# A change to a kernel

A Trainium2 kernel in Tile for eight cores. Each change is traced through the code before it is run; then its result is given, and at the end why.

## The inputs

From the reference program:

~~~python
kernel_name = 'mk_prb_d2_jaxref_r4_b72f57'
~~~

The reference program's inputs, by name, type and shape, before any split over the cores:

~~~text
L0_attn_x: bfloat16 [4, 512, 512]
L0_attn_Wq: bfloat16 [512, 512]
L0_attn_bq: bfloat16 [512]
L0_attn_Wk: bfloat16 [512, 128]
L0_attn_bk: bfloat16 [128]
L0_attn_Wv: bfloat16 [512, 128]
L0_attn_bv: bfloat16 [128]
L0_attn_Wo: bfloat16 [128, 512]
L0_attn_bo: bfloat16 [512]
L0_ffn_w_gate: bfloat16 [512, 8]
L0_ffn_w1: bfloat16 [8, 512, 1024]
L0_ffn_w3: bfloat16 [8, 512, 1024]
L0_ffn_w2: bfloat16 [8, 1024, 512]
L1_attn_w_qkv: bfloat16 [512, 1536]
L1_attn_w_out: bfloat16 [512, 512]
L1_ffn_w_fc: bfloat16 [1280, 512]
L1_ffn_w_proj: bfloat16 [512, 1280]
~~~

## The kernel

This version passes the check below. Parts that the changes do not touch are left out, as marked.

~~~python
# ... lines 1 to 3 stand in the diff
import concourse.bass as bass
from concourse.replica_groups import get_cc_xor_peer_info, get_hbm_peer
OP = mybir.AluOpType
AF = mybir.ActivationFunctionType
AX = mybir.AxisListType
BF = mybir.dt.bfloat16
F32 = mybir.dt.float32
U32 = mybir.dt.uint32
CAP = 96
FT = 266
NEG = -1.0e30
GROUPS = [list(range(8))]
SC = 1.0 / float(np.sqrt(np.float32(32.0)))
def input_shard_spec():
    ab = ("core_a", "core_b")
    e8 = ("core_a", "core_b", "hbm")
    return {
        "L0_attn_x": (ab, None, None),
        "L0_ffn_w1": (e8, None, None),
        "L0_ffn_w3": (e8, None, None),
        "L0_ffn_w2": (e8, None, None),
    }
def _tables():
    bf = ml_dtypes.bfloat16
    i = np.arange(128)
    ident = np.eye(128)
# ... lines 30 to 32 left out
    iota = np.broadcast_to(np.arange(CAP)[None, :], (128, CAP))
    cb = np.concatenate([ident, stri, iota, tri_t], axis=1).astype(bf)
# ... lines 35 to 38 left out
    ft = np.zeros((2, 128, FT), np.float32)
    mt = np.zeros((2, 128, 768), np.float32)
    for h in range(2):
        for t, ti in enumerate((h, 3 - h, 1 - h, 2 + h)):
            ft[h, :, t * 64:(t + 1) * 64] = cs[ti]
        ft[h, :, 256] = h
        ft[h, :, 257] = 1 - h
        ft[h, :, 258:266] = np.arange(8)
        mt[h, :, 128:256] = tri_add
        mt[h, :, 640:768] = tri_add
        if h == 0:
            mt[h, :, 0:128] = NEG
        else:
            mt[h, :, 256:384] = NEG
    return cb, ft, mt.astype(bf)
def kernel(tc, ins, outs):
    nc = tc.nc
    out = outs[0]
    PE, V, S, G, SP = nc.tensor, nc.vector, nc.scalar, nc.gpsimd, nc.sync
    pid = SP.partition_id()
    hb = pid % 2
    cb_np, ft_np, mt_np = _tables()
    cb_d = nc.inline_tensor(cb_np, name="cb_d")
    ft_d = nc.inline_tensor(ft_np, name="ft_d")
    mt_d = nc.inline_tensor(mt_np, name="mt_d")
    def after(dma, first):
        tc.add_manual_dep(dma.ins, first.ins.name,
                          mybir.DependencyInfo(mybir.DependencyClass.Sync, mybir.DependencyReason.DATA),
                          reason="load behind the exchange")
    def order(later, first):
        tc.add_manual_dep(later.ins, first.ins.name,
# ... lines 70 to 129 stand in the diff
        G.memset(spad[:], 0.0)
        onesf = per.tile([128, 128], F32, name="onesf")
        G.memset(onesf[:], 1.0)
        st = per.tile([128, 4, 6], F32, name="st")
        mv = per.tile([128, 4, 2], F32, name="mv")
# ... lines 135 to 153 stand in the diff
                PE.transpose(p[:, c * 128:(c + 1) * 128], x[:, t, c * 128:(c + 1) * 128], ident)
            eng(xT[:, t, 0:4].rearrange("p c n -> p (c n)"), p[:, 0:512])
        pg = mm_ps()
        for c in range(4):
            PE.matmul(pg[:, 0:8], ones[:], wgt[:, c, :], start=c == 0, stop=c == 3)
# ... lines 159 to 166 stand in the diff
            for c in range(4):
                PE.matmul(pg2[:, 8 * t:8 * t + 8], xT[:, t, c, :], wgt[:, c, :], start=c == 0, stop=c == 3)
        lg = per.tile([128, 2, 8], F32, name="lg")
        for t in range(2):
            V.scalar_tensor_tensor(lg[:, t, :], csg[:], nmu[:, t:t + 1], pg2[:, 8 * t:8 * t + 8], OP.mult, OP.add)
            V.tensor_scalar(lg[:, t, :], lg[:, t, :], rstd[:, t:t + 1], None, OP.mult)
        th = per.tile([128, 2, 8], F32, name="th")
        S.activation(th[:], lg[:], AF.Tanh, scale=1.0 / 30.0)
        mx = per.tile([128, 2, 8], F32, name="mx")
        ix = per.tile([128, 2, 8], U32, name="ix")
        ixf = per.tile([128, 2, 2], F32, name="ixf")
        mk = per.tile([128, 2, 8], BF, name="mk")
        m0 = per.tile([128, 2, 8], F32, name="m0")
        for t in range(2):
            V.max_with_indices(mx[:, t, :], ix[:, t, :], th[:, t, :])
        V.tensor_copy(ixf[:], ix[:, :, 0:2])
        for t in range(2):
            V.tensor_scalar(m0[:, t, :], io8, ixf[:, t, 0:1], None, OP.is_equal)
            V.scalar_tensor_tensor(mk[:, t, :], io8, ixf[:, t, 1:2], m0[:, t, :], OP.is_equal, OP.add)
        pp = mm_ps()
        PE.matmul(pp[:, 0:8], stri, mk[:, 0, :], start=True, stop=True)
        PE.matmul(pp[:, 8:16], ones[:], mk[:, 0, :], start=True, stop=False)
# ... lines 189 to 195 stand in the diff
            PE.transpose(p[:, t * 128:(t + 1) * 128], spad[:, t, :], ident)
        V.tensor_copy(xT[:, :, 4, :], p[:, 0:512].rearrange("p (t n) -> p t n", t=4))
        pcs = mm_ps()
        for c in range(4):
            PE.matmul(pcs[:, 0:256], ones[:], wall[:, c, 128:384], start=c == 0, stop=c == 3)
        S.copy(rpad[0:1, 128:384], pcs[0:1, 0:256])
        qk = per.tile([128, 4, 256], F32, name="qk")
        vv = per.tile([128, 4, 128], BF, name="vv")
        def project(t, lo, hi):
            p = mm_ps()
            for c in range(4):
                PE.matmul(p[:, lo:hi], xT[:, t, c, :], wall[:, c, lo:hi], start=c == 0, stop=False)
            PE.matmul(p[:, lo:hi], xT[:, t, 4, :], rpad[:, lo:hi], start=False, stop=True)
            return p
        for t in (2, 3, 0, 1):
            p = project(t, 128, 384)
            S.activation(qk[:, t, 128:256], p[:, 128:256], AF.Copy, scale=rstd[:, t:t + 1])
            S.activation(vv[:, t, :], p[:, 256:384], AF.Copy, scale=rstd[:, t:t + 1])
        posm = per.tile([128, 16], F32, name="posm")
        V.scalar_tensor_tensor(posm[:], pp[:, 0:16], 1.0, mk[:].rearrange("p t e -> p (t e)"), OP.add, OP.mult)
        posb = per.tile([128, 2, 8], BF, name="posb")
        V.tensor_scalar(posb[:].rearrange("p t e -> p (t e)"), posm[:], -1.0, None, OP.add)
        oh = per.tile([128, 2, 8, CAP], BF, name="oh")
        xn = per.tile([128, 2, 512], BF, name="xn")
        for t in range(2):
            V.tensor_scalar(xn[:, t, :], x[:, t, :], mv[:, t, 0:1], rstd[:, t:t + 1], OP.subtract, OP.mult)
        for (t, hf, eng) in ((0, 0, V), (1, 0, V), (0, 1, V), (1, 1, V)):
            es = slice(4 * hf, 4 * hf + 4)
            ohl = eng.tensor_tensor(oh[:, t, es], iota.unsqueeze(1).broadcast_to([128, 4, CAP]),
                              posb[:, t, es].unsqueeze(2).broadcast_to([128, 4, CAP]), OP.is_equal)
        snd = per.tile([128, 8, 4, CAP], BF, name="snd")
        for hf in range(2):
            for c in range(4):
                p = mm_ps()
                for t in range(2):
                    PE.matmul(p[:, 0:4 * CAP], xn[:, t, c * 128:(c + 1) * 128], oh[:, t, 4 * hf:4 * hf + 4, :],
                              start=t == 0, stop=t == 1)
                dst = snd[:, 4 * hf:4 * hf + 4, c, :]
                src = p[:, 0:4 * CAP].rearrange("p (e s) -> p e s", e=4)
                if c % 2 == 0:
                    V.tensor_copy(dst, src)
                else:
                    S.copy(dst, src)
        rx = per.tile([128, 8, 4, CAP], BF, name="rx")
        with tc.collective(replica_groups=GROUPS, shared_outs=[rx[:]], sems=1) as cc:
            (sem,) = cc.sems
            inc = cc.remote_dma_broadcast_einops(rx[:], snd[:], remote_sem=sem, rearrange="R p S c f -> S p R c f")
            cc.wait_inc(sem, inc, acquire=[rx[:]])
        fq = per.tile([128, 4, 4, 2, 32], F32, name="fq", tag="bs")
        with nc.allow_low_precision(reason="folded query weight is a bf16 matmul operand"):
            w5 = wq[:].rearrange("p c (h g d) -> p (c h) g d", h=4, g=4)
            fq4 = fq[:].rearrange("p c h g d -> p (c h) g d")
            G.tensor_tensor(fq4, w5[:, :, 0:2, :], w5[:, :, 2:4, :], OP.add)
            for c in range(4):
                G.tensor_tensor(wall[:, c, 0:128].rearrange("p (h d) -> p h d", h=4), fq[:, c, :, 0, :], fq[:, c, :, 1, :], OP.add)
# ... lines 251 to 263 stand in the diff
        sm = per.tile([128, 2], F32, name="sm")
        for t in range(2):
            S.activation(ex[:, t, :], th[:, t, :], AF.Exp, scale=30.0, bias=nm[:, t:t + 1], accum_out=sm[:, t:t + 1])
        V.reciprocal(sm[:], sm[:])
        V.tensor_scalar(sm[:], sm[:], 0.5, None, OP.mult)
        wg = per.tile([128, 2, 8], F32, name="wg")
# ... lines 270 to 279 stand in the diff
            ta = wk.tile([128, nh, 2, 16], F32, name=f"ta{h0}")
# ... lines 281 to 287 stand in the diff
        nmx = per.tile([128, 8], F32, name="nmx")
        sme = per.tile([128, 2, 4], F32, name="sme")
        pA = per.tile([128, 4, 256], BF, name="pA")
        pB = per.tile([128, 4, 512], BF, name="pB")
        pT = per.tile([128, 4, 6, 128], BF, name="pT")
        ysb = per.tile([128, 2, 128], BF, name="ysb")
# ... lines 294 to 299 stand in the diff
                PE.transpose(p[:, t * 128:(t + 1) * 128], qr[:, t, 0:4, :].rearrange("p h d -> p (h d)"), ident)
            for t in range(4):
                s = 2 + slot[t]
                PE.transpose(p[:, s * 128:(s + 1) * 128], qr[:, t, 4:8, :].rearrange("p h d -> p (h d)"), ident)
            V.tensor_copy(qT[:].rearrange("p t n -> p (t n)"), p[:, 0:256])
            V.tensor_copy(kT[:].rearrange("p t n -> p (t n)"), p[:, 256:768])
            yield
            for t in range(2):
                mask, keys, pr_ = (mka, kTf[:, 128:384], pA) if t == 0 else (mkb, kTf, pB)
                n = 256 if t == 0 else 512
                for hh in range(2):
                    for h in (2 * hh, 2 * hh + 1):
                        o = 4 * t + h
                        p = mm_ps()
                        PE.matmul(p[:, 0:n], ident, mask, start=True, stop=False)
                        PE.matmul(p[:, 0:n], qT[32 * h:32 * h + 32, t, :], keys[32 * h:32 * h + 32, :], start=False, stop=True)
                        V.tensor_reduce(nmx[:, o:o + 1], p[:, 0:n], AX.X, OP.max)
                        V.tensor_scalar(nmx[:, o:o + 1], nmx[:, o:o + 1], -SC, None, OP.mult)
                        S.activation(pr_[:, h, :], p[:, 0:n], AF.Exp, scale=SC, bias=nmx[:, o:o + 1], accum_out=sme[:, t, h:h + 1])
                    yield
            V.reciprocal(sme[:], sme[:])
            for h in range(4):
                p = tr_ps()
                for b in range(2):
                    PE.transpose(p[:, b * 128:(b + 1) * 128], pA[:, h, b * 128:(b + 1) * 128], ident)
                for b in range(4):
                    PE.transpose(p[:, (2 + b) * 128:(3 + b) * 128], pB[:, h, b * 128:(b + 1) * 128], ident)
                if h % 2 == 0:
                    V.tensor_copy(pT[:, h].rearrange("p t n -> p (t n)"), p[:, 0:768])
                else:
                    S.copy(pT[:, h].rearrange("p t n -> p (t n)"), p[:, 0:768])
                if h % 2 == 1:
                    yield
            kt_tile = [3, 2, 0, 1]
            py = mm_ps()
            for t in range(2):
                blocks = [(0, 2), (1, 0)] if t == 0 else [(2 + b, kt_tile[b]) for b in range(4)]
                for h in range(4):
                    for n, (b, kt) in enumerate(blocks):
                        PE.matmul(py[:, t * 128 + h * 32:t * 128 + h * 32 + 32], pT[:, h, b, :], vv[:, kt, h * 32:h * 32 + 32],
                                  start=n == 0, stop=n == len(blocks) - 1)
            V.tensor_tensor(ysb[:].rearrange("p t (h d) -> p (t h) d", h=4), py[:, 0:256].rearrange("p (g d) -> p g d", d=32),
                            sme[:].rearrange("p t h -> p (t h)").unsqueeze(2).broadcast_to([128, 8, 32]), OP.mult)
            yield
            p = tr_ps()
            for t in range(2):
                PE.transpose(p[:, t * 128:(t + 1) * 128], ysb[:, t, :], ident)
            V.tensor_copy(yT[:].rearrange("p t n -> p (t n)"), p[:, 0:256])
            yield
            for t in range(2):
                p = mm_ps()
                PE.matmul(p[:], yT[:, t, :], wo[:], start=True, stop=False)
                PE.matmul(p[:], ones[:], bo[:], start=False, stop=True)
                V.tensor_tensor(xa[:, t, :], p[:], x[:, t, :], OP.add)
            yield
# ... lines 355 to 386 stand in the diff
        ow = per.tile([128, 2, 8, CAP], BF, name="ow")
        owT = per.tile([CAP, 8, 2, 128], BF, name="owT")
        for t in range(2):
            G.tensor_tensor(ow[:, t], oh[:, t], wg[:, t, :].unsqueeze(2).broadcast_to([128, 8, CAP]), OP.mult)
            p = tr_ps()
            for e in range(8):
                PE.transpose(p[0:CAP, e * 128:(e + 1) * 128], ow[:, t, e, :], ident)
            S.copy(owT[:, :, t, :], p[0:CAP, :].rearrange("p (e n) -> p e n", e=8))
        asum = per.tile([128, 2, 4], F32, name="asum")
        for (w, j) in ((wfc, 0), (wpj, 1)):
            wf = w[:].rearrange("p c n -> p (c n)")
            for q in range(4):
                junk = wk.tile([128, 1280], BF, name="junk")
                with nc.allow_low_precision(reason="discarded elementwise output"):
                    S.activation(junk[:], wf[:, q * 1280:(q + 1) * 1280], AF.Abs, accum_out=asum[:, j, q:q + 1])
        am = per.tile([128, 2], F32, name="am")
        thr = per.tile([128, 2], F32, name="thr")
        nthr = per.tile([128, 2], F32, name="nthr")
        fsc = per.tile([128, 1], F32, name="fsc")
        pm = mm_ps()
        PE.matmul(pm[:, 0:8], onesf[:], asum[:].rearrange("p j q -> p (j q)"), start=True, stop=True)
        V.tensor_reduce(am[:], pm[:, 0:8].rearrange("p (j q) -> p j q", j=2), AX.X, OP.add)
        V.tensor_scalar(am[:], am[:], 1.0 / 655360.0, 1e-5, OP.mult, OP.max)
        V.tensor_scalar(thr[:], am[:], 0.7, None, OP.mult)
        V.tensor_scalar(nthr[:], am[:], -0.7, None, OP.mult)
        V.tensor_tensor(fsc[:], am[:, 0:1], am[:, 0:1], OP.mult)
        V.tensor_tensor(fsc[:], fsc[:], am[:, 1:2], OP.mult)
        for (w, j) in ((wfc, 0), (wpj, 1)):
            wf = w[:].rearrange("p c n -> p (c n)")
            for q in range(8):
                ws = wf[:, q * 640:(q + 1) * 640]
# ... lines 418 to 530 stand in the diff
                    rows = slice(64 * jj + 32 * j2, 64 * jj + 32 * j2 + 32)
                    PE.matmul(pa[:, j2, 0:256], kvo[rows, 0, m, 0:128], q1[rows, m, :], start=True, stop=True)
                    PE.matmul(pa[:, j2, 256:384], kvo[rows, 0, m, 128:256], q1[rows, m, 128:256], start=True, stop=True)
                S.activation(peo[:, m, 2 * jj:2 * jj + 2, :], pa[:, :, 0:384], AF.Exp, scale=SC)
# ... lines 535 to 543 stand in the diff
                    rows = slice(64 * jj + 32 * j2, 64 * jj + 32 * j2 + 32)
                    PE.matmul(pa[:, j2, 0:128], kvp[rows, 0, m, 0:128], q1[rows, m, 128:256], start=True, stop=True)
# ... lines 546 to 551 stand in the diff
                    rows = slice(32 * j, 32 * j + 32)
                    hc = slice(m * 128 + 32 * j, m * 128 + 32 * j + 32)
                    def lw(v, o):
                        return v[:, hc] if isv == 0 else o
                    pz = po[rows, isv]
                    PE.matmul(pz[:, 0:256], lw(vo[:, 0], ones[:, 0:32]), peo[:, m, j, 0:256], start=True, stop=False)
                    PE.matmul(pz[:, 128:256], lw(vo[:, 1], ones[:, 0:32]), peo[:, m, j, 256:384], start=False, stop=False)
                    PE.matmul(pz[:, 128:256], lw(vp[:, 0], ones[:, 0:32]), pep[:, m, j, 0:128], start=False, stop=False)
                    PE.matmul(pz[:, 0:128], lw(vs[:, 0], of[:, 0, :]), pep[:, m, j, 128:256], start=False, stop=False)
                    PE.matmul(pz[:, 128:256], lw(vs[:, 1], of[:, 1, :]), pep[:, m, j, 128:256], start=False, stop=True)
# ... lines 562 to 604 stand in the diff
~~~

## The check

Each version is built for the chip and then run in the instruction-level simulator with its race detector on. The run must end, and the outputs must be finite and agree with the reference within bounds. A version can fail by a data race, a semaphore race, a deadlock, NaN or inf, wrong values, a read of memory that it has not written, or a refusal by the build. The simulator fills memory that was never written with NaN and refuses most reads of bytes that still belong to an earlier tile. Tile gives a tile its slot at its first write; tiles of one tag take their slots in the order in which the code first writes them, while other ready work may be reordered; a deadlock over slots is found when the kernel is built. The race detector takes semaphore waits and drains, with what follows from them, as order. Queue order serves between TensorE's matmuls and transposes, except in the row-tile case below; on another engine it does not order a compute instruction's write after an earlier compute instruction's read, whatever the distance. It also counts as data races, when nothing orders them, two engines on one PSUM bank and 32-partition quadrant, reads included; two matmuls from different row tiles of one tiling mode into one bank and quadrant; and two Pool instructions in which different Q7 cores both read or both write the same 16 partitions, the cores being counted from each operand's start partition. A wait on an engine's compute instruction covers its earlier compute instructions. Most reads of SBUF or PSUM bytes last written under another tensor's name are refused, padding included.

## Change 1, to the kernel above

~~~diff
--- before.py
+++ after.py
@@ -1,3 +1,4 @@
+import contextlib
 import numpy as np
 import ml_dtypes
 from concourse import mybir
@@ -70,60 +71,55 @@
                           mybir.DependencyInfo(mybir.DependencyClass.NoSync, mybir.DependencyReason.DATA),
                           reason="issue order")
         return later
+    PEO = {mybir.EngineType.PE}
     with tc.sbuf_pool(name="per", bufs=1) as per, \
             tc.sbuf_pool(name="wk", bufs=2) as wk, \
-            tc.psum_pool(name="ps", bufs=3) as psp, \
             tc.psum_pool(name="pt", bufs=2) as ptp:
-        half = [None, 1]
-        def pair_ps():
-            return psp.tile([128, 2, 512], F32, name="a")
+        singles = contextlib.ExitStack()
+        psp = singles.enter_context(tc.psum_pool(name="ps", bufs=6))
         def mm_ps():
-            if half[1] == 1:
-                half[0], half[1] = pair_ps(), 0
-            else:
-                half[1] = 1
-            return half[0][:, half[1], :]
+            return psp.tile([128, 512], F32, name="a")
         def tr_ps():
             return ptp.tile([128, 1024], BF, name="t")
         x = per.tile([128, 4, 512], BF, name="x")
         x_in = ins["L0_attn_x"]
         offs = [hb * 128, 384 - hb * 128, 128 - hb * 128, 256 + hb * 128]
-        for t in range(2):
-            SP.dma_start(out=x[:, t, :], in_=x_in[0, bass.ds(offs[t], 128), :])
         cb = per.tile([128, 384 + CAP], BF, name="cb")
         S.dma_start(out=cb[:], in_=cb_d[:, :])
         ident, stri, iota, tri_t = cb[:, 0:128], cb[:, 128:256], cb[:, 256:256 + CAP], cb[:, 256 + CAP:384 + CAP]
         wgt = per.tile([128, 4, 8], BF, name="wgt")
         S.dma_start(out=wgt[:], in_=ins["L0_ffn_w_gate"][:, :].rearrange("(c p) n -> p c n", p=128))
-        ft = per.tile([128, FT], F32, name="ft")
-        SP.dma_start(out=ft[:], in_=ft_d[bass.ds(hb, 1), :, :].rearrange("o p n -> p (o n)"))
-        for t in range(2, 4):
+        for t in range(4):
             SP.dma_start(out=x[:, t, :], in_=x_in[0, bass.ds(offs[t], 128), :])
-        flg = ft[:, 256:258]
-        io8 = ft[:, 258:266]
         wall = per.tile([128, 4, 384], BF, name="wall")
         wq = per.tile([128, 4, 512], BF, name="wq")
-        S.dma_start(out=wall[:, :, 128:256], in_=ins["L0_attn_Wk"][:, :].rearrange("(c p) n -> p c n", p=128))
-        S.dma_start(out=wall[:, :, 256:384], in_=ins["L0_attn_Wv"][:, :].rearrange("(c p) n -> p c n", p=128))
-        SP.dma_start(out=wq[:], in_=ins["L0_attn_Wq"][:, :].rearrange("(c p) n -> p c n", p=128))
         rpad = per.tile([128, 384], BF, name="rpad")
         V.memset(rpad[:], 0.0)
         bq = per.tile([128, 512], BF, name="bq")
         bo = per.tile([128, 512], BF, name="bo")
         V.memset(bo[:], 0.0)
+        dmy = per.tile([128, 4], F32, name="dmy")
+        V.memset(dmy[:], 1.0)
+        S.dma_start(out=rpad[32:33, 128:256], in_=ins["L0_attn_bk"][:].rearrange("(o n) -> o n", o=1))
+        S.dma_start(out=rpad[32:33, 256:384], in_=ins["L0_attn_bv"][:].rearrange("(o n) -> o n", o=1))
+        S.activation(dmy[:], dmy[:], AF.Sqrt)
+        SP.dma_start(out=wall[:, :, 128:256], in_=ins["L0_attn_Wk"][:, :].rearrange("(c p) n -> p c n", p=128))
+        SP.dma_start(out=wall[:, :, 256:384], in_=ins["L0_attn_Wv"][:, :].rearrange("(c p) n -> p c n", p=128))
+        ft = per.tile([128, FT], F32, name="ft")
+        SP.dma_start(out=ft[:], in_=ft_d[bass.ds(hb, 1), :, :].rearrange("o p n -> p (o n)"))
+        flg = ft[:, 256:258]
+        io8 = ft[:, 258:266]
+        w13 = per.tile([128, 2, 4, 1024], BF, name="w13")
+        w1, w3 = w13[:, 0], w13[:, 1]
+        SP.dma_start(out=w1, in_=ins["L0_ffn_w1"][0].rearrange("(c p) n -> p c n", p=128))
+        SP.dma_start(out=w3, in_=ins["L0_ffn_w3"][0].rearrange("(c p) n -> p c n", p=128))
+        SP.dma_start(out=wq[:], in_=ins["L0_attn_Wq"][:, :].rearrange("(c p) n -> p c n", p=128))
         SP.dma_start(out=bq[32:33, :], in_=ins["L0_attn_bq"][:].rearrange("(o n) -> o n", o=1))
-        SP.dma_start(out=rpad[32:33, 128:256], in_=ins["L0_attn_bk"][:].rearrange("(o n) -> o n", o=1))
-        SP.dma_start(out=rpad[32:33, 256:384], in_=ins["L0_attn_bv"][:].rearrange("(o n) -> o n", o=1))
         SP.dma_start(out=bo[0:1, :], in_=ins["L0_attn_bo"][:].rearrange("(o n) -> o n", o=1))
         mt = per.tile([128, 768], BF, name="mt")
         SP.dma_start(out=mt[:], in_=mt_d[bass.ds(hb, 1), :, :].rearrange("o p n -> p (o n)"))
         mka, mkb = mt[:, 0:256], mt[:, 256:768]
-        w13 = per.tile([128, 2, 4, 1024], BF, name="w13")
-        w1, w3 = w13[:, 0], w13[:, 1]
-        SP.dma_start(out=w1, in_=ins["L0_ffn_w1"][0].rearrange("(c p) n -> p c n", p=128))
-        SP.dma_start(out=w3, in_=ins["L0_ffn_w3"][0].rearrange("(c p) n -> p c n", p=128))
         wo = per.tile([128, 512], BF, name="wo")
-        SP.dma_start(out=wo[:], in_=ins["L0_attn_Wo"][:, :])
         ones = per.tile([128, 128], BF, name="ones")
         V.memset(ones[:], 1.0)
         spad = per.tile([128, 4, 128], BF, name="spad")
@@ -135,19 +131,16 @@
         rstd = per.tile([128, 4], F32, name="rstd")
         nmu = per.tile([128, 4], F32, name="nmu")
         sd = per.tile([128, 4], F32, name="sd")
-        dmy = per.tile([128, 4], F32, name="dmy")
         xT = per.tile([128, 4, 5, 128], BF, name="xT")
         csg = per.tile([128, 8], F32, name="csg")
-        def stats(a, b, behind=None):
-            for t in range(a, b):
-                i1 = V.bn_stats(st[:, t, :], x[:, t, :])
-                if behind is not None:
-                    order(i1, behind)
+        def stats():
+            for t in range(4):
+                V.bn_stats(st[:, t, :], x[:, t, :])
                 V.bn_aggr(mv[:, t, :], st[:, t, :])
-            V.tensor_scalar(sd[:, a:b], mv[:, a:b, 1], 1e-5, None, OP.add)
-            S.activation(sd[:, a:b], sd[:, a:b], AF.Sqrt)
-            V.tensor_scalar(nmu[:, a:b], mv[:, a:b, 0], -1.0, None, OP.mult)
-            return V.reciprocal(rstd[:, a:b], sd[:, a:b])
+            V.tensor_scalar(sd[:], mv[:, :, 1], 1e-5, None, OP.add)
+            S.activation(sd[:], sd[:], AF.Sqrt)
+            V.tensor_scalar(nmu[:], mv[:, :, 0], -1.0, None, OP.mult)
+            V.reciprocal(rstd[:], sd[:])
         def transpose_x(t, eng):
             p = tr_ps()
             for c in range(4):
@@ -159,8 +152,7 @@
         transpose_x(0, S.copy)
         transpose_x(1, S.copy)
         V.tensor_copy(csg[:], pg[:, 0:8])
-        rs01 = stats(0, 2)
-        stats(2, 4, rs01)
+        stats()
         S.activation(dmy[:], sd[:], AF.Tanh)
         pg2 = mm_ps()
         for t in range(2):
@@ -189,7 +181,7 @@
         PE.matmul(pp[:, 8:16], stri, mk[:, 1, :], start=False, stop=True)
         V.tensor_copy(spad[:, :, 0], nmu[:])
         V.tensor_copy(spad[:, :, 32], sd[:])
-        transpose_x(2, V.tensor_copy)
+        transpose_x(2, S.copy)
         transpose_x(3, S.copy)
         p = tr_ps()
         for t in range(4):
@@ -251,13 +243,6 @@
             rq = V.tensor_reduce(rpad[32:33, 0:128].rearrange("p (h d) -> p h d", h=4),
                                  bq[32:33, :].rearrange("p (h g d) -> p h d g", h=4, g=4), AX.X, OP.add)
         order(rq, ohl)
-        pcs = mm_ps()
-        for c in range(4):
-            PE.matmul(pcs[:, 0:128], ones[:], wall[:, c, 0:128], start=c == 0, stop=c == 3)
-        S.copy(rpad[0:1, 0:128], pcs[0:1, 0:128])
-        for t in range(2):
-            p = project(t, 0, 128)
-            S.activation(qk[:, t, 0:128], p[:, 0:128], AF.Copy, scale=rstd[:, t:t + 1])
         nm = per.tile([128, 2], F32, name="nm")
         order(V.tensor_scalar(nm[:], mx[:, :, 0], -30.0, None, OP.mult), ohl)
         ex = per.tile([128, 2, 8], F32, name="ex")
@@ -270,10 +255,9 @@
         for t in range(2):
             V.scalar_tensor_tensor(wg[:, t, :], ex[:, t, :], sm[:, t:t + 1], mk[:, t, :], OP.mult, OP.mult)
         qr = per.tile([128, 4, 8, 32], BF, name="qr")
-        for t in (2, 3, 0, 1):
-            h0, eng = (0, V) if t < 2 else (4, G)
-            nh = 8 - h0
-            v5 = qk[:, t, h0 * 32:256].rearrange("p (h d two) -> p h d two", d=16, two=2)
+        def rope(eng, t, h0, h1):
+            nh = h1 - h0
+            v5 = qk[:, t, h0 * 32:h1 * 32].rearrange("p (h d two) -> p h d two", d=16, two=2)
             x1_ = v5[:, :, :, 0].unsqueeze(2).broadcast_to([128, nh, 2, 16])
             x2_ = v5[:, :, :, 1].unsqueeze(2).broadcast_to([128, nh, 2, 16])
             tab = ft[:, t * 64:(t + 1) * 64].rearrange("p (a b d) -> p a b d", a=2, b=2)
@@ -281,7 +265,9 @@
             tb = wk.tile([128, nh, 2, 16], F32, name=f"tb{h0}")
             eng.tensor_tensor(ta[:], x1_, tab[:, 0].unsqueeze(1).broadcast_to([128, nh, 2, 16]), OP.mult)
             eng.tensor_tensor(tb[:], x2_, tab[:, 1].unsqueeze(1).broadcast_to([128, nh, 2, 16]), OP.mult)
-            eng.tensor_tensor(qr[:, t, h0:8, :].rearrange("p h (b d) -> p h b d", b=2), ta[:], tb[:], OP.add)
+            eng.tensor_tensor(qr[:, t, h0:h1, :].rearrange("p h (b d) -> p h b d", b=2), ta[:], tb[:], OP.add)
+        for t in (2, 3, 0, 1):
+            rope(G, t, 4, 8)
         qT = per.tile([128, 2, 128], BF, name="qT")
         kT = per.tile([128, 4, 128], BF, name="kT")
         kTf = kT[:].rearrange("p t n -> p (t n)")
@@ -294,6 +280,17 @@
         yT = per.tile([128, 2, 128], BF, name="yT")
         xa = per.tile([128, 2, 512], F32, name="xa")
         def attention():
+            pcs = mm_ps()
+            for c in range(4):
+                PE.matmul(pcs[:, 0:128], ones[:], wall[:, c, 0:128], start=c == 0, stop=c == 3)
+            S.copy(rpad[0:1, 0:128], pcs[0:1, 0:128])
+            yield
+            for t in range(2):
+                p = project(t, 0, 128)
+                S.activation(qk[:, t, 0:128], p[:, 0:128], AF.Copy, scale=rstd[:, t:t + 1])
+                rope(V, t, 0, 4)
+            yield
+            yield
             slot = [2, 3, 1, 0]
             p = tr_ps()
             for t in range(2):
@@ -355,32 +352,32 @@
         hT = per.tile([128, 8, CAP // 16, 8, 16], BF, name="hT")
         gate = None
         att = attention()
-        with tc.manual_schedule(engines={mybir.EngineType.PE}):
-            for _ in range(2):
-                next(att, None)
+        with tc.manual_schedule(engines=PEO):
             for hf in range(2):
                 for i in range(8):
-                    pq = pair_ps()
+                    pq = [mm_ps(), mm_ps()]
                     for (j, w) in ((0, w1), (1, w3)):
                         for c in range(4):
-                            PE.matmul(pq[:, j, 0:4 * CAP], w[:, c, i * 128:(i + 1) * 128], rx[:, 4 * hf:4 * hf + 4, c, :],
+                            PE.matmul(pq[j][:, 0:4 * CAP], w[:, c, i * 128:(i + 1) * 128], rx[:, 4 * hf:4 * hf + 4, c, :],
                                       start=c == 0, stop=c == 3)
                     sl = wk.tile([128, 4 * CAP], F32, name="sl")
-                    S.activation(sl[:], pq[:, 0, 0:4 * CAP], AF.Tanh, scale=0.5)
+                    S.activation(sl[:], pq[0][:, 0:4 * CAP], AF.Tanh, scale=0.5)
                     su = wk.tile([128, 4 * CAP], F32, name="su")
-                    V.scalar_tensor_tensor(su[:], sl[:], 1.0, pq[:, 0, 0:4 * CAP], OP.add, OP.mult)
+                    V.scalar_tensor_tensor(su[:], sl[:], 1.0, pq[0][:, 0:4 * CAP], OP.add, OP.mult)
                     last = V.tensor_tensor(hT[:, i, :, 4 * hf:4 * hf + 4, :].rearrange("p t r q -> p r t q"),
                                            su[:].rearrange("p (r t q) -> p r t q", r=4, q=16),
-                                           pq[:, 1, 0:4 * CAP].rearrange("p (r t q) -> p r t q", r=4, q=16), OP.mult)
+                                           pq[1][:, 0:4 * CAP].rearrange("p (r t q) -> p r t q", r=4, q=16), OP.mult)
                     if gate is None:
                         gate = last
-                    next(att, None)
+                    if 8 * hf + i >= 2:
+                        next(att, None)
         S.activation(dmy[:, 0:2], sl[:, 0:2], AF.Sqrt, scale=0.0)
         w2 = per.tile([128, 8, 512], BF, name="w2")
         wfc = per.tile([128, 10, 512], BF, name="wfc")
         wpj = per.tile([128, 4, 1280], BF, name="wpj")
         wqkv = per.tile([128, 4, 1536], BF, name="wqkv")
         wout = per.tile([128, 4, 512], BF, name="wout")
+        after(SP.dma_start(out=wo[:], in_=ins["L0_attn_Wo"][:, :]), gate)
         for (dst, src_) in ((w2, ins["L0_ffn_w2"][0]), (wfc, ins["L1_ffn_w_fc"]), (wpj, ins["L1_ffn_w_proj"]),
                             (wqkv, ins["L1_attn_w_qkv"]), (wout, ins["L1_attn_w_out"])):
             after(SP.dma_start(out=dst[:], in_=src_[:, :].rearrange("(c p) n -> p c n", p=128)), gate)
@@ -418,113 +415,125 @@
                 lt = wk.tile([128, 640], BF, name="lt")
                 V.tensor_scalar(lt[:], ws, nthr[:, j:j + 1], None, OP.is_lt)
                 V.tensor_scalar(ws, ws, thr[:, j:j + 1], None, OP.is_gt)
-                G.tensor_tensor(ws, ws, lt[:], OP.subtract)
+                lsub = (V if j == 0 else G).tensor_tensor(ws, ws, lt[:], OP.subtract)
         NT = CAP // 16
         ys = [per.tile([128, 4, 512], BF, name="ys0", tag="xT"), per.tile([128, 2, 512], BF, name="ys1", tag="xn")]
-        for t in range(NT):
-            p = mm_ps()
-            for i in range(8):
-                PE.matmul(p[:], hT[:, i, t].rearrange("p r q -> p (r q)"), w2[:, i, :], start=i == 0, stop=i == 7)
-            if t % 2 == 0:
-                V.tensor_copy(ys[t // 4][:, t % 4, :], p[:])
-            else:
-                S.copy(ys[t // 4][:, t % 4, :], p[:])
-        z = per.tile([CAP, 8, 512], BF, name="z")
-        with tc.collective(replica_groups=GROUPS, shared_outs=[z[:]], sems=2) as cc:
-            incs = [cc.remote_dma_broadcast_einops(z[lo:hi], ys[n][:], remote_sem=cc.sems[n],
-                                                   rearrange="R (S q) t f -> S (t q) R f")
-                    for n, (lo, hi) in enumerate(((0, 64), (64, 96)))]
-            for n, (lo, hi) in enumerate(((0, 64), (64, 96))):
-                cc.wait_inc(cc.sems[n], incs[n], acquire=[z[lo:hi]])
         fcT = per.tile([128, 4, 1280], BF, name="fcT", tag="w13")
         pjT = per.tile([128, 10, 512], BF, name="pjT")
-        for k2 in range(5):
-            p = tr_ps()
-            for kk in range(2):
-                for c in range(4):
-                    PE.transpose(p[:, (kk * 4 + c) * 128:(kk * 4 + c + 1) * 128], wfc[:, 2 * k2 + kk, c * 128:(c + 1) * 128], ident)
-            for kk in range(2):
-                dst = fcT[:, :, (2 * k2 + kk) * 128:(2 * k2 + kk + 1) * 128]
-                src = p[:, kk * 512:(kk + 1) * 512].rearrange("p (c n) -> p c n", c=4)
-                if kk == 0:
-                    V.tensor_copy(dst, src)
-                else:
-                    S.copy(dst, src)
-        for k2 in range(5):
-            p = tr_ps()
-            for kk in range(2):
-                for c in range(4):
-                    PE.transpose(p[:, (kk * 4 + c) * 128:(kk * 4 + c + 1) * 128],
-                                 wpj[:, c, (2 * k2 + kk) * 128:(2 * k2 + kk + 1) * 128], ident)
-            dst = pjT[:, 2 * k2:2 * k2 + 2, :].rearrange("p k n -> p (k n)")
-            if k2 % 2 == 0:
-                V.tensor_copy(dst, p[:])
-            else:
-                S.copy(dst, p[:])
+        z = per.tile([CAP, 8, 512], BF, name="z")
         xx = per.tile([128, 2, 512], F32, name="xx", tag="wq")
-        for t in range(2):
-            p = mm_ps()
-            for e in range(8):
-                PE.matmul(p[:], owT[:, e, t, :], z[:, e, :], start=e == 0, stop=e == 7)
-            V.tensor_tensor(xx[:, t, :], p[:], xa[:, t, :], OP.add)
         st1 = per.tile([128, 2, 6], F32, name="st1")
         mv1 = per.tile([128, 2, 2], F32, name="mv1")
         rs1 = per.tile([128, 2], F32, name="rs1")
         xn1 = per.tile([128, 2, 512], BF, name="xn1")
         x1T = per.tile([128, 4, 256], BF, name="x1T")
-        for t in range(2):
-            V.bn_stats(st1[:, t, :], xx[:, t, :])
-            V.bn_aggr(mv1[:, t, :], st1[:, t, :])
-            V.tensor_scalar(rs1[:, t:t + 1], mv1[:, t, 1:2], 1e-5, None, OP.add)
-            S.activation(rs1[:, t:t + 1], rs1[:, t:t + 1], AF.Sqrt)
-            V.reciprocal(rs1[:, t:t + 1], rs1[:, t:t + 1])
-            V.tensor_scalar(xn1[:, t, :], xx[:, t, :], mv1[:, t, 0:1], rs1[:, t:t + 1], OP.subtract, OP.mult)
-            p = tr_ps()
-            for c in range(4):
-                PE.transpose(p[:, c * 128:(c + 1) * 128], xn1[:, t, c * 128:(c + 1) * 128], ident)
-            V.tensor_copy(x1T[:, :, t * 128:(t + 1) * 128], p[:, 0:512].rearrange("p (c n) -> p c n", c=4))
-        S.activation(dmy[:, 0:2], rs1[:], AF.Exp, scale=0.0)
         kvo = per.tile([128, 2, 4, 256], BF, name="kvo", tag="snd")
         kvp = per.tile([128, 2, 4, 256], BF, name="kvp", tag="pB")
         q1 = per.tile([128, 4, 256], BF, name="q1")
         qs = per.tile([128, 4, 256], BF, name="qs")
-        for m in range(4):
-            p = mm_ps()
-            for c in range(4):
-                PE.matmul(p[:, 0:256], wqkv[:, c, 512 + m * 128:512 + (m + 1) * 128], x1T[:, c, :], start=c == 0, stop=c == 3)
-            V.tensor_copy(kvo[:, 0, m, :], p[:, 0:256])
         vo = kvo[:, 1].rearrange("p c n -> p (c n)").rearrange("p (t n) -> p t n", t=2)
         vp = kvp[:, 1].rearrange("p c n -> p (c n)").rearrange("p (t n) -> p t n", t=2)
-        for t in range(2):
-            p = mm_ps()
-            for c in range(4):
-                PE.matmul(p[:], x1T[:, c, t * 128:(t + 1) * 128], wqkv[:, c, 1024:1536], start=c == 0, stop=c == 3)
-            S.copy(vo[:, t, :], p[:])
-        nbr_inc = [None]
-        with tc.collective(replica_groups=GROUPS, shared_outs=[kvp[:]], sems=2, stream="pair") as cc:
-            for arm in tc.SwitchCoreId([mybir.EngineType.Pool], n=128):
-                nb = get_hbm_peer(arm.pa)
-                nbr_inc[0] = nb.peer_dma_mask.bit_count()
+        of = per.tile([128, 2, 32], BF, name="of")
+        with tc.manual_schedule(engines=PEO):
+            for t in range(NT):
+                p = mm_ps()
+                for i in range(8):
+                    PE.matmul(p[:], hT[:, i, t].rearrange("p r q -> p (r q)"), w2[:, i, :], start=i == 0, stop=i == 7)
+                if t % 2 == 0:
+                    V.tensor_copy(ys[t // 4][:, t % 4, :], p[:])
+                else:
+                    S.copy(ys[t // 4][:, t % 4, :], p[:])
+            with tc.collective(replica_groups=GROUPS, shared_outs=[z[:]], sems=2) as cc:
+                incs = []
+                for n, (lo, hi) in enumerate(((0, 64), (64, 96))):
+                    incs.append(cc.remote_dma_broadcast_einops(z[lo:hi], ys[n][:], remote_sem=cc.sems[n],
+                                                               rearrange="R (S q) t f -> S (t q) R f"))
+                    order(cc.last_trigger, lsub)
+                for n, (lo, hi) in enumerate(((0, 64), (64, 96))):
+                    cc.wait_inc(cc.sems[n], incs[n], acquire=[z[lo:hi]])
+            for k2 in range(5):
+                p = tr_ps()
+                for kk in range(2):
+                    for c in range(4):
+                        PE.transpose(p[:, (kk * 4 + c) * 128:(kk * 4 + c + 1) * 128], wfc[:, 2 * k2 + kk, c * 128:(c + 1) * 128], ident)
+                dst = fcT[:, :, 2 * k2 * 128:(2 * k2 + 2) * 128].rearrange("p c (k n) -> p c k n", k=2)
+                src = p[:].rearrange("p (k c n) -> p c k n", k=2, c=4)
+                if k2 % 2 == 0:
+                    V.tensor_copy(dst, src)
+                else:
+                    S.copy(dst, src)
+            for t in range(2):
+                p = mm_ps()
+                for e in range(8):
+                    PE.matmul(p[:], owT[:, e, t, :], z[:, e, :], start=e == 0, stop=e == 7)
+                V.tensor_tensor(xx[:, t, :], p[:], xa[:, t, :], OP.add)
+                V.bn_stats(st1[:, t, :], xx[:, t, :])
+                V.bn_aggr(mv1[:, t, :], st1[:, t, :])
+                V.tensor_scalar(rs1[:, t:t + 1], mv1[:, t, 1:2], 1e-5, None, OP.add)
+                S.activation(rs1[:, t:t + 1], rs1[:, t:t + 1], AF.Sqrt)
+                V.reciprocal(rs1[:, t:t + 1], rs1[:, t:t + 1])
+                V.tensor_scalar(xn1[:, t, :], xx[:, t, :], mv1[:, t, 0:1], rs1[:, t:t + 1], OP.subtract, OP.mult)
+            S.activation(dmy[:, 0:2], rs1[:], AF.Exp, scale=0.0)
+            def project_transposes(a, b):
+                for k2 in range(a, b):
+                    p = tr_ps()
+                    for kk in range(2):
+                        for c in range(4):
+                            PE.transpose(p[:, (kk * 4 + c) * 128:(kk * 4 + c + 1) * 128],
+                                         wpj[:, c, (2 * k2 + kk) * 128:(2 * k2 + kk + 1) * 128], ident)
+                    S.copy(pjT[:, 2 * k2:2 * k2 + 2, :].rearrange("p k n -> p (k n)"), p[:])
+            def norm_transpose(t):
+                p = tr_ps()
+                for c in range(4):
+                    PE.transpose(p[:, c * 128:(c + 1) * 128], xn1[:, t, c * 128:(c + 1) * 128], ident)
+                V.tensor_copy(x1T[:, :, t * 128:(t + 1) * 128], p[:, 0:512].rearrange("p (c n) -> p c n", c=4))
+            def values(t):
+                p = mm_ps()
+                for c in range(4):
+                    PE.matmul(p[:], x1T[:, c, t * 128:(t + 1) * 128], wqkv[:, c, 1024:1536], start=c == 0, stop=c == 3)
+                S.copy(vo[:, t, :], p[:])
+            project_transposes(0, 3)
+            norm_transpose(0)
+            values(0)
+            norm_transpose(1)
+            for m in range(4):
+                p = mm_ps()
+                for c in range(4):
+                    PE.matmul(p[:, 0:256], wqkv[:, c, 512 + m * 128:512 + (m + 1) * 128], x1T[:, c, :], start=c == 0, stop=c == 3)
+                V.tensor_copy(kvo[:, 0, m, :], p[:, 0:256])
+            values(1)
+            nbr_inc = [None]
+            with tc.collective(replica_groups=GROUPS, shared_outs=[kvp[:]], sems=2, stream="pair") as cc:
+                for arm in tc.SwitchCoreId([mybir.EngineType.Pool], n=128):
+                    nb = get_hbm_peer(arm.pa)
+                    nbr_inc[0] = nb.peer_dma_mask.bit_count()
+                    for n in range(2):
+                        cc.remote_dma(kvp[:, n], kvo[:, n], remote_sem=cc.sems[n], pid=nb.peer_pid,
+                                      routing_id=nb.peer_routing_id, dma_engine_mask=nb.peer_dma_mask)
                 for n in range(2):
-                    cc.remote_dma(kvp[:, n], kvo[:, n], remote_sem=cc.sems[n], pid=nb.peer_pid,
-                                  routing_id=nb.peer_routing_id, dma_engine_mask=nb.peer_dma_mask)
-            for n in range(2):
-                cc.wait_inc(cc.sems[n], nbr_inc[0], acquire=[kvp[:, n]])
-        for m in range(4):
-            p = mm_ps()
-            for c in range(4):
-                PE.matmul(p[:, 0:256], wqkv[:, c, m * 128:(m + 1) * 128], x1T[:, c, :], start=c == 0, stop=c == 3)
-            V.tensor_copy(q1[:, m, :], p[:, 0:256])
-        for t in range(2):
-            G.tensor_scalar(qs[:, :, t * 128:(t + 1) * 128], q1[:, :, t * 128:(t + 1) * 128], flg[:, t:t + 1], None, OP.mult)
+                    cc.wait_inc(cc.sems[n], nbr_inc[0], acquire=[kvp[:, n]])
+            for m in range(4):
+                p = mm_ps()
+                for c in range(4):
+                    PE.matmul(p[:, 0:256], wqkv[:, c, m * 128:(m + 1) * 128], x1T[:, c, :], start=c == 0, stop=c == 3)
+                V.tensor_copy(q1[:, m, :], p[:, 0:256])
+                for t in range(2):
+                    V.tensor_scalar(qs[:, m, t * 128:(t + 1) * 128], p[:, t * 128:(t + 1) * 128], flg[:, t:t + 1], None, OP.mult)
+            project_transposes(3, 5)
+            for t in range(2):
+                V.tensor_scalar(of[:, t, :], ones[:, 0:32], flg[:, t:t + 1], None, OP.mult)
+        singles.close()
+        pairs = contextlib.ExitStack()
+        pairp = pairs.enter_context(tc.psum_pool(name="pp", bufs=3, reuse_waits="tile"))
+        def pair_ps():
+            return pairp.tile([128, 2, 512], F32, name="b")
         oT = per.tile([128, 4, 256], BF, name="oT")
         peo = per.tile([128, 4, 4, 384], BF, name="peo", tag="hT")
         pep = per.tile([128, 4, 4, 256], BF, name="pep", tag="z")
         vs = per.tile([128, 2, 512], BF, name="vs")
-        of = per.tile([128, 2, 32], BF, name="of")
-        for t in range(2):
-            G.tensor_scalar(of[:, t, :], ones[:, 0:32], flg[:, t:t + 1], None, OP.mult)
-        for m in range(4):
+        r2 = per.tile([128, 10, 256], BF, name="r2", tag="rx")
+        bs = per.tile([128, 2, 512], F32, name="bs")
+        def own_scores(m):
             for jj in range(2):
                 pa = pair_ps()
                 for j2 in range(2):
@@ -535,9 +544,7 @@
             for t in range(2):
                 blk = peo[:, m, :, 256 * t:256 * t + 128]
                 V.tensor_tensor(blk, blk, tri_t.unsqueeze(1).broadcast_to([128, 4, 128]), OP.mult)
-        for t in range(2):
-            V.tensor_scalar(vs[:, t, :], vp[:, t, :], flg[:, t:t + 1], None, OP.mult)
-        for m in range(4):
+        def peer_scores(m):
             for jj in range(2):
                 pa = pair_ps()
                 for j2 in range(2):
@@ -546,6 +553,7 @@
                     PE.matmul(pa[:, j2, 128:256], kvp[rows, 0, m, 0:128], qs[rows, m, 0:128], start=True, stop=False)
                     PE.matmul(pa[:, j2, 128:256], kvp[rows, 0, m, 128:256], qs[rows, m, 128:256], start=False, stop=True)
                 S.activation(pep[:, m, 2 * jj:2 * jj + 2, :], pa[:, :, 0:256], AF.Exp, scale=SC)
+        def attend(m):
             po = pair_ps()
             for isv in (0, 1):
                 for j in range(4):
@@ -562,43 +570,66 @@
             rc = wk.tile([128, 256], F32, name="rc")
             V.reciprocal(rc[:], po[:, 1, 0:256])
             V.tensor_tensor(oT[:, m, :], po[:, 0, 0:256], rc[:], OP.mult)
-        r2 = per.tile([128, 10, 256], BF, name="r2", tag="rx")
-        for k2 in range(5):
-            p = mm_ps()
-            for kk in range(2):
-                k = 2 * k2 + kk
+        def feed_up(k0, k1):
+            p = pair_ps()
+            pf = p[:].rearrange("p b n -> p (b n)")
+            for k in range(k0, k1):
+                o = (k - k0) * 256
                 for c in range(4):
-                    PE.matmul(p[:, kk * 256:(kk + 1) * 256], fcT[:, c, k * 128:(k + 1) * 128], x1T[:, c, :], start=c == 0, stop=c == 3)
-            V.tensor_scalar(r2[:, 2 * k2:2 * k2 + 2, :].rearrange("p k n -> p (k n)"), p[:], 0.0, None, OP.max)
-            G.tensor_tensor(r2[:, 2 * k2:2 * k2 + 2, :], r2[:, 2 * k2:2 * k2 + 2, :], r2[:, 2 * k2:2 * k2 + 2, :], OP.mult)
-        bs = per.tile([128, 2, 512], F32, name="bs")
-        for t in range(2):
-            pf = mm_ps()
+                    PE.matmul(pf[:, o:o + 256], fcT[:, c, k * 128:(k + 1) * 128], x1T[:, c, :], start=c == 0, stop=c == 3)
+            n = (k1 - k0) * 256
+            rr = wk.tile([128, 1024], BF, name="rr", tag="junk")
+            V.tensor_scalar(rr[:, 0:n], pf[:, 0:n], 0.0, None, OP.max)
+            G.tensor_tensor(r2[:, k0:k1, :].rearrange("p k n -> p (k n)"), rr[:, 0:n], rr[:, 0:n], OP.mult)
+        def feed_down(t):
+            p = pair_ps()
             for k in range(10):
-                PE.matmul(pf[:], r2[:, k, t * 128:(t + 1) * 128], pjT[:, k, :], start=k == 0, stop=k == 9)
-            V.scalar_tensor_tensor(bs[:, t, :], pf[:], fsc[:, 0:1], xx[:, t, :], OP.mult, OP.add)
-        fin = per.tile([128, 2, 512], BF, name="fin", tag="xn1")
-        ev = [per.tile([128, 7, 512], BF, name="ev0", tag="w2"), per.tile([128, 7, 512], BF, name="ev1", tag="wfc")]
-        for t in range(2):
-            p = mm_ps()
-            for m in range(4):
-                PE.matmul(p[:], oT[:, m, t * 128:(t + 1) * 128], wout[:, m, :], start=m == 0, stop=m == 3)
-            V.tensor_tensor(fin[:, t, :], p[:], bs[:, t, :], OP.add)
+                PE.matmul(p[:, 0, :], r2[:, k, t * 128:(t + 1) * 128], pjT[:, k, :], start=k == 0, stop=k == 9)
+            V.scalar_tensor_tensor(bs[:, t, :], p[:, 0, :], fsc[:, 0:1], xx[:, t, :], OP.mult, OP.add)
+        with tc.manual_schedule(engines=PEO):
+            own_scores(0)
+            feed_up(0, 4)
+            own_scores(1)
+            feed_up(4, 8)
+            own_scores(2)
+            feed_up(8, 10)
+            own_scores(3)
+            for t in range(2):
+                V.tensor_scalar(vs[:, t, :], vp[:, t, :], flg[:, t:t + 1], None, OP.mult)
+            peer_scores(0)
+            feed_down(0)
+            peer_scores(1)
+            attend(0)
+            peer_scores(2)
+            feed_down(1)
+            attend(1)
+            peer_scores(3)
+            attend(2)
+            attend(3)
+            fin = per.tile([128, 2, 512], BF, name="fin", tag="xn1")
+            ev = [per.tile([128, 8, 512], BF, name="ev0", tag="w2"), per.tile([128, 8, 512], BF, name="ev1", tag="wfc")]
+            for t in range(2):
+                p = pair_ps()
+                for m in range(4):
+                    PE.matmul(p[:, 0, :], oT[:, m, t * 128:(t + 1) * 128], wout[:, m, :], start=m == 0, stop=m == 3)
+                V.tensor_tensor(fin[:, t, :], p[:, 0, :], bs[:, t, :], OP.add)
+        for t in range(2):
             with tc.collective(replica_groups=GROUPS, shared_outs=[ev[t][:]], sems=1, stream=f"out{t}") as cc:
                 (sem,) = cc.sems
                 for arm in tc.SwitchCoreId([mybir.EngineType.Pool], n=128):
                     r = arm.logical % 8
                     if r:
                         to = get_cc_xor_peer_info(arm.logical, r)
-                        cc.remote_dma(ev[t][:, r - 1], fin[:, t], remote_sem=sem, pid=to.peer_pid,
+                        cc.remote_dma(ev[t][:, r ^ t], fin[:, t], remote_sem=sem, pid=to.peer_pid,
                                       routing_id=to.peer_routing_id, dma_engine_mask=to.peer_dma_mask)
                     else:
-                        total = sum(get_cc_xor_peer_info(arm.logical + s, s).peer_dma_mask.bit_count() for s in range(1, 8))
+                        total = sum(get_cc_xor_peer_info(arm.logical + q, q).peer_dma_mask.bit_count() for q in range(1, 8))
                         cc.wait_entry_barrier(synchronizes=[])
                         cc.wait_inc(sem, total, acquire=[ev[t][:]])
-        with tc.If(pid < 1):
-            for t in range(2):
-                for r in range(8):
-                    b, h = r // 2, r % 2
-                    ti = h if t == 0 else 3 - h
-                    SP.dma_start(out=out[b, ti * 128:(ti + 1) * 128, :], in_=fin[:, t, :] if r == 0 else ev[t][:, r - 1, :])
+            with tc.If(pid < 1):
+                lo = 256 * t
+                SP.dma_start(out=out[0, 128 * (3 * t):128 * (3 * t) + 128, :], in_=fin[:, t, :])
+                SP.dma_start(out=out[0, 128 * (1 + t):128 * (1 + t) + 128, :], in_=ev[t][:, 1 - t, :])
+                for b in range(1, 4):
+                    SP.dma_start(out=out[b, lo:lo + 256, :].rearrange("(h p) f -> p h f", p=128), in_=ev[t][:, 2 * b:2 * b + 2, :])
+        pairs.close()
~~~

### Trace

1. Hunks in order.
 - `contextlib` is imported.
 - `psp` becomes six one-bank tiles (tag `a`) and `pair_ps` leaves the first part.
 - Loads are reordered: `x` in one loop, `bk`/`bv` moved to the scalar queue, `w13` before `wq`, and the early `wo` load removed. `dmy` is memset and run through Sqrt.
 - `stats()` covers four tiles at once; `transpose_x(2)` evacuates on ScalarE.
 - The query projection and query rope move into `attention()`; `rope` becomes a function.
 - In the FFN loop `pq` is two tiles, and `next(att)` runs when `8 * hf + i >= 2`.
 - A `wo` load appears after that loop.
 - The middle part (`ys`, `z`, `fcT`, `xx`, `x1T`, `kvo`, `kvp`, `q1`, `qs`, `of`, `pjT`) goes under a PE manual schedule. `qs` and `of` move to VectorE; `order(cc.last_trigger, lsub)` is added.
 - `singles.close()`, then pool `pp` with three pairs. Scores, feed-forward and `attend` become interleaved functions, with `rr` on tag `junk`.
 - `ev` grows to 8 slots, indexed `r ^ t`; output DMAs go under one `If` per `t`.

2. PSUM space. Does the first part fit? `ps` takes 6 x 2 KiB and `pt` takes 2 tiles of 1024 bf16 = 2 x 2 KiB, so 16 KiB per partition, the whole of PSUM. After `singles.close()` the pool `pp` takes 3 x 4 KiB = 12 KiB beside the 4 KiB of `pt`, again 16 KiB. `ps` is entered after `pt`, so it closes as the innermost pool. Space closes.

3. FFN pairs. At trip 0 `pq[0]` is written by four matmuls, then `pq[1]`. Tanh reads `pq[0]`, `su` reads `pq[0]`, and the product reads `pq[1]`. Each tile is one bank holding 4*96 = 384 fp32 columns, under the 512 limit. Readers and writers of one tile are ordered by Tile. At trip 2 the attention part takes one further `a` tile after the pair; six slots hold them. At the last trip nothing keeps a tile open. This closes.

4. Does attention finish within its calls? The yields are: after the `pcs` copy, after the projections, an empty one (3); after the `qT`/`kT` copies (1); two per `t` in the scores (4); at `h` 1 and 3 (2); after `ysb` (1); after `yT` (1); after `xa` (1). That is 13. Calls happen for indices 2 to 15, which is 14. Call 1 falls at index 2 and call 13 at index 14 (`hf` = 1, `i` = 6). So `xa` is fully issued in the loop, and the count is enough.

5. Operands inside `attention()`. `rpad[32:33, 0:128]` is written by `rq` and `rpad[0:1, 0:128]` by the copy from `pcs`, both before `project(t, 0, 128)`. `qk[:, t, 0:128]` is written before `rope(V, t, 0, 4)`. `qr[:, t, 4:8]` comes from `rope(G, t, 4, 8)`, called earlier. `mka`, `mkb` and `vv` are also written earlier. The last part reads `wo`:
`PE.matmul(p[:], yT[:, t, :], wo[:], start=True, stop=False)`.
Who writes `wo` before this?

6. The only `wo` lines are these. `wo = per.tile([128, 512], BF, name="wo")` stays. `SP.dma_start(out=wo[:], in_=ins["L0_attn_Wo"][:, :])`, which stood after it, is removed. `after(SP.dma_start(out=wo[:], in_=ins["L0_attn_Wo"][:, :]), gate)` is added after `wout`, at the indentation outside the `with tc.manual_schedule(engines=PEO)` loop. The generator body runs in Python at call 13, so the matmuls on `wo` are issued at index 14, while the DMA is issued after index 15. No unseen stretch bears on this: the omitted stretches (lines 30 to 32 and 35 to 38) lie around the tables.

7. Could Tile turn the late load into the source of the earlier matmul? Dependencies follow the access history in issue order: at the matmul, `wo` has no writer, so no read-after-write edge exists. When the DMA comes, the matmul is an earlier reader, so the edge runs the other way: the load waits for the matmul. `gate` only makes the load wait for the first `hT` product as well. Thus both `wo` matmuls read bytes that nothing has written under that name, on every schedule. The tile does not even have its slot yet, since that comes at the first write. If the read ran anyway, `wo` would give NaN or another tile's bytes in `xa` and then in `xx`. Finding: a read before the first write.

8. Do the other late loads share the fault? `w2`, `wfc`, `wpj`, `wqkv` and `wout` are read only after their loads. `w13` and `bo` are loaded early. They close.

9. Final exchange. For `t` = 0 the senders fill slots 1 to 7; for `t` = 1 `r ^ 1` fills 0, 3, 2, 5, 4, 7, 6. The reads are `1 - t` (slot 1, then slot 0) and 2 to 7. Slot 0 for `t` = 0 and slot 1 for `t` = 1 are never read. For `b` = 1, `t` = 1, slot 2 is core 3, whose tile is 3 - 1 = 2, at rows 256 to 383; this matches the old mapping. The 8 KiB tiles fit the `w2` and `wfc` slots (8 and 10 KiB). This closes.

10. Engines. `qs` is now VectorE with a single PSUM tensor input and an SBUF output; the pointer scalar from `flg` does not count against the one-PSUM-input limit that the Trainium skill's PSUM page gives. `fcT` and `pjT` evacuations are VectorE or ScalarE. The Pool multiply in `feed_up` reads `rr` in SBUF, so Pool never touches PSUM. `rr` has 1024 columns in a `junk` slot of 1280. `of` is written before `attend` reads it. These close.

11. Accumulation in `feed_up`. Each 256-column group starts after the former group in its bank has stopped: for `k` = 0, 1 in bank 0 and `k` = 2, 3 in bank 1. The skill's PSUM page says a start clears only bits, not data, so finished groups keep their values. This closes.

12. Weighing. The one fault is the `wo` read at call 13 ahead of its load. It is certain on every schedule and lies ahead of everything later in the kernel. The build or simulator is forecast to meet it as a read of unwritten memory; NaN downstream would be only its consequence, and a refusal or stall over the missing slot is the less likely form.

Verdict before the run: it reads memory that it has not written, or goes out of bounds (chance of passing: 4 in 100).

### Result

The version read memory that it had not written, or went out of bounds.

~~~text
concourse.bass_interp.WorkerFailure: Worker process crashed during simulation: 1 (exit code 1), 2 (exit code 1), 3 (exit code 1), 4 (exit code 1), 5 (exit code 1), 6 (exit code 1), 7 (exit code 1), 8 (exit code 1)
Worker 1 raised RuntimeError: Attempt to read data for sbuf tensor wo_141 (id: 18) accessed memory that's uninitialized
(The other workers' errors are in this exception's `raised`, and on stderr.)
~~~

## Trying a fix

Steps 6 and 7 already found this fault: `wo_141` in the message is the tile `wo`, and workers 1 to 8 all crashed. The load has to be issued before call 13 yet after `gate` exists; directly behind `gate = last` meets both and keeps it deferred.

~~~diff
--- before.py
+++ after.py
@@ -370,4 +370,5 @@
                     if gate is None:
                         gate = last
+                        after(SP.dma_start(out=wo[:], in_=ins["L0_attn_Wo"][:, :]), gate)
                     if 8 * hf + i >= 2:
                         next(att, None)
@@ -378,5 +379,4 @@
         wqkv = per.tile([128, 4, 1536], BF, name="wqkv")
         wout = per.tile([128, 4, 512], BF, name="wout")
-        after(SP.dma_start(out=wo[:], in_=ins["L0_attn_Wo"][:, :]), gate)
         for (dst, src_) in ((w2, ins["L0_ffn_w2"][0]), (wfc, ins["L1_ffn_w_fc"]), (wpj, ins["L1_ffn_w_proj"]),
                             (wqkv, ins["L1_attn_w_qkv"]), (wout, ins["L1_attn_w_out"])):
~~~

The load is now issued once, at index 0, and both matmuls on `wo` at index 14, so Tile gives them a read-after-write wait. Its wait on `gate` closes no cycle, because the first `hT` product needs nothing from `wo`. Space and slot counts stay the same. The main risk is a second fault behind the first, in the pool switch to `pp`, the `lsub` order or the two output exchanges. A pass is more likely than not. Chance of passing: 77 in 100.

The patched version passed the check.

The run confirms that issuing the load at index 0 removes the failed read, and that the pools, `ev` slots and exchanges behind it hold in the simulator; the patched version was not run on a chip. The patch cures the fault and keeps the load behind `gate`, with the rest of the change intact. The old early line beside the `wo` tile should also serve (not run), but would give up that deferral.

## Why change 1 failed

The deciding rule: Tile derives dependencies from the accesses in the order in which the code issues them, so without a manual dependency a reader waits for a writer only if that writer was issued earlier. Before the change the `wo` load stood right after its tile, ahead of the whole generator.

The result on a chip would be harmed too: TensorE would multiply whatever bytes lie there, and the result goes into `xa`, then `xx` and the output (not run).

The trace in hindsight. Steps 4 to 7 decided it.

The patched version passed, so the closings of steps 2, 3 and 8 to 11 hold in the simulator as far as this check reaches.

To carry over. When a load is moved later in a kernel whose work is issued by a Python generator, count the `next` calls and check that the load is issued before the call that emits its first reader.
